# A change to a kernel

A Trainium2 kernel in raw Bass. Each change is traced through the code before it is run; then its result is given, and at the end why.

## The inputs

From the reference program:

~~~python
kernel_name = 'mk_decoder_preln_d1_seqx_r4_f5f559'
~~~

The reference program's inputs, by name, type and shape:

~~~text
x: float32 [4, 512, 512]
ctx_2048: float32 [4, 512, 512]
L0_attn_Wq: float32 [512, 2048]
L0_attn_bq: float32 [2048]
L0_attn_Wk: float32 [512, 2048]
L0_attn_bk: float32 [2048]
L0_attn_Wv: float32 [512, 2048]
L0_attn_bv: float32 [2048]
L0_attn_Wo: float32 [2048, 512]
L0_attn_bo: float32 [512]
L0_xattn_gamma: float32 []
L0_ffn_w1: float32 [1365, 512]
L0_ffn_w3: float32 [1365, 512]
L0_ffn_w2: float32 [512, 1365]
~~~

## The kernel

This version passes the check below. Parts that the changes do not touch are left out, as marked.

~~~python
from contextlib import ExitStack
import concourse.bass as bass
from concourse import mybir
F32 = mybir.dt.float32
F32R = mybir.dt.float32r
I32 = mybir.dt.int32
ACT = mybir.ActivationFunctionType
ALU = mybir.AluOpType
AX = mybir.AxisListType.X
P = 128
B, T, C = 4, 512, 512
CK = C // P
TJ = T // P
NH, HG = 16, 4
GROUPS = NH // HG
PB = 2
PASSES = B // PB
EPS = 1e-5
SCALE_A = float(P) ** -0.5
XH, XD = 8, 64
SCALE_X = float(XD) ** -0.5
HID = int(2 * C * 4 / 3)
HC = -(-HID // P)
HP = HC * P
SHIFT = 0.125
WP = 105
WS = HID * C // WP // GROUPS
assert WP * WS * GROUPS == HID * C
RING_A, RING_B, RING_C = 4, 2, 2
A_TILES = PB * CK + 2 * GROUPS * PB * CK
B_TILES = PB * CK + GROUPS * PB * CK
C_TILES = 4 * GROUPS + GROUPS * PB * HG
MV = 2 * GROUPS * PB * CK
W_LOADS = 2 * GROUPS
def newton_rsqrt(dve, link, y, tmp, v):
    link(dve.tensor_scalar(v, v, EPS, None, ALU.add))
    link(dve.tensor_scalar(tmp.bitcast(I32), v.bitcast(I32), 1, None, ALU.logical_shift_right))
    link(dve.tensor_scalar(y.bitcast(I32), tmp.bitcast(I32), -1.0, float(0x5F3759DF), ALU.mult, ALU.add))
    for _ in range(4):
        link(dve.tensor_tensor(tmp, y, y, ALU.mult))
        link(dve.tensor_tensor(tmp, tmp, v, ALU.mult))
        link(dve.tensor_scalar(tmp, tmp, -0.5, 1.5, ALU.mult, ALU.add))
        link(dve.tensor_tensor(y, y, tmp, ALU.mult))
def three_passes(pe, out, wh, wl, xh, xl, start, stop):
    pe.matmul(out, wh, xh, start=start, stop=False)
    pe.matmul(out, wh, xl, start=False, stop=False)
    return pe.matmul(out, wl, xh, start=False, stop=stop)
def decoder_block(nc, x, ctx, wa, wb, wq_t, bq_col, bkv, bo, gamma, w1t, w3t, w2t, out):
    x1_dram = nc.dram_tensor("x1_scratch", [B, T, C], F32, kind="Internal").ap()
    stat_dram = nc.dram_tensor("stat_scratch", [B, T, 2], F32, kind="Internal").ap()
    beta_dram = nc.dram_tensor("beta_scratch", [W_LOADS, HG * P], F32, kind="Internal").ap()
    wq_dram = [nc.dram_tensor(f"ternary_scratch{w}", list(v.shape), F32, kind="Internal").ap()
# ... lines 53 to 56 left out
    with stack:
        def sem(name):
            return stack.enter_context(nc.semaphore(name))
# ... lines 60 to 73 left out
        ident = stack.enter_context(nc.sbuf_tensor("ident", [P, P], F32))
        wsum = stack.enter_context(nc.sbuf_tensor("wsum", [P, 3, GROUPS], F32))
        wmean = stack.enter_context(nc.sbuf_tensor("wmean", [P, 3], F32))
        wthr = stack.enter_context(nc.sbuf_tensor("wthr", [P, 2, 3], F32))
        wscale = stack.enter_context(nc.sbuf_tensor("wscale", [P, 1], F32))
        bank = [stack.enter_context(nc.psum_tensor(f"bank{i}", [P, 512], F32)) for i in range(8)]
        CREDIT = {"dve": ("y", "u0_free", "u1_free", "w_q"), "act": ("w_abs",), "pool": ("gl2",), "sp": ("w_stored",)}
        def credit(eng, name):
            for c in CREDIT[name]:
                eng.sem_inc(s[c], 1)
        def gate(eng, name):
            eng.sem_inc(s["gate_" + name], 1)
        mem_a = ExitStack()
        def sa(name, shape, dt=F32):
            return mem_a.enter_context(nc.sbuf_tensor(name, shape, dt))
        mem_w = ExitStack()
        wraw = mem_w.enter_context(nc.sbuf_tensor("wraw", [WP, 3, WS], F32))
        wlow = mem_w.enter_context(nc.sbuf_tensor("wlow", [WP, WS], F32))
# ... lines 92 to 118 left out
        def a_bank(u):
            return bank[u % RING_A]
        def b_bank(u):
            return bank[RING_A + u % RING_B]
        def c_bank(u):
            return bank[RING_A + RING_B + u % RING_C]
        def a_xt(p, u):
            return A_TILES * p + u
        def a_m(p, g, u):
            return g * 8 + (A_TILES * p + PB * CK + u)
        def a_v(p, g, u):
            return g * 8 + (A_TILES * p + PB * CK + GROUPS * 8 + u)
        def b_g(p, u):
            return B_TILES * p + u
        def b_z(p, g, u):
            return g * 8 + (B_TILES * p + PB * CK + u)
        def c_s(p, g, pr):
            return g * 4 + (C_TILES * p + pr)
        def c_t(p, g, pr):
            return g * 4 + (C_TILES * p + 2 + pr)
        def c_out(p, g, u):
            return g * 8 + (C_TILES * p + 4 * GROUPS + u)
        def mv_m(p, g, u):
            return g * 8 + (MV * p + u)
        def mv_v(p, g, u):
            return g * 8 + (MV * p + GROUPS * 8 + u)
        def load_of(p, k):
            return k + W_LOADS * p
        def wait_bank(eng, free, index, ring):
            if isinstance(index, int) and index < ring:
                return
            eng.wait_ge(s[free], index - (ring - 1))
        def last_step(p, k):
            return p == PASSES - 1 and isinstance(k, int) and k == W_LOADS - 1
        mem_b = ExitStack()
        def sb(name, shape, dt=F32):
            return mem_b.enter_context(nc.sbuf_tensor(name, shape, dt))
# ... lines 156 to 159 left out
        pxh, pxl = sb("pxh", [P, CK, C], F32R), sb("pxl", [P, CK, C], F32R)
        pe_x = sb("pe_x", [P, 4, C])
# ... lines 162 to 165 left out
        vts = sb("vts", [P, 4, CK, P], F32R)
        x2 = sb("x2", [P, TJ, C])
        x2res = sb("x2res", [P, TJ, C])
        x3f = sb("x3f", [P, C])
        th, uu, gf = sb("th", [P, T]), sb("uu", [P, T]), sb("gf", [P, T])
        stx = sb("stx", [P, XH, 2])
        xmx, xrs, xri = sb("xmx", [P, 4]), sb("xrs", [P, 4]), sb("xri", [P, 4])
        gam = sb("gam", [P, 1])
        bst_b, mv_b = sb("bst_b", [P, TJ, 6]), sb("mv_b", [P, TJ, 2])
        rstd_b, ntmp_b, nvar_b = sb("rstd_b", [P, TJ]), sb("ntmp_b", [P, TJ]), sb("nvar_b", [P, TJ])
        mem_b.close()
        s_bank, t_bank, r_bank, u_bank = bank[0:2], bank[2:4], bank[4], bank[5:7]
        y_bank = [bank[7], bank[5]]
        S_TILES = 4 * XH
        T_TILES = XH + 4 * XH + TJ
        U_PIECES = 2 * HC
        LINK_B = 2 + 1 + 19
        def t_v(b, h):
            return b * T_TILES + (5 * h - 4 if h else 0)
        def t_p(b, h, q):
            return b * T_TILES + (5 * (h + 1) - 3 + q if h < XH - 1 else 5 * XH - 4 + q)
        def t_x3(b, t):
            return b * T_TILES + (XH + 4 * XH + t)
        def pieces(h, q):
            n = 4 * h + q
            return range(U_PIECES * n // S_TILES, U_PIECES * (n + 1) // S_TILES)
        def chunk_rows(i):
            return min(P, HID - P * i)
        def turns(engine_loop, body):
            body(0, None)
            with engine_loop(1, B) as b:
                body(b, b - 1)
            body(None, B - 1)
        def rows(t, b):
            return t[b] if isinstance(b, int) else t[bass.ds(b, 1)].rearrange("a t c -> (a t) c")
        def sp_head(sp, b, h):
            slot, n = h % 2, b * XH + h
            if h >= 2 or not isinstance(b, int):
                sp.wait_ge(s["ql"], n - 1)
                gate(sp, "sp")
                sp.wait_ge(s["t_ready"], t_v(b, h - 2) + 1 if h >= 2 else t_v(b - 1, XH - 2 + h) + 1)
            for half in range(2):
                part = slice(XD * half, XD * (half + 1))
                sp.dma_start(x1d[part, slot, :], rows(x1_dram, b)[XD * h:XD * (h + 1), :]).then_inc(s[f"x1d_in{slot}"], 16)
                sp.dma_start(kd[part, slot, :], rows(ctx, b)[XD * h:XD * (h + 1), :]).then_inc(s[f"kd_in{slot}"], 16)
        def sp_stats(sp, b):
            if not isinstance(b, int):
                sp.wait_ge(s["xq"], b * XH)
            for half in range(2):
                sp.dma_start(stx[XD * half:XD * (half + 1)], rows(stat_dram, b).rearrange("(h p) c -> p h c", p=XD)).then_inc(s["st_in"], 16)
        def sp_turn(sp, b, f):
            if b is not None:
                sp_stats(sp, b)
                sp_head(sp, b, 0)
                sp_head(sp, b, 1)
                if not isinstance(b, int):
                    sp.wait_ge(s["x2_kept"], b * TJ)
                sp.dma_start(x2[:], rows(x1_dram, b).rearrange("(t p) c -> p t c", p=P)).then_inc(s["x2_in"], 16)
                for h in range(2, XH):
                    sp_head(sp, b, h)
            if f is not None:
                for t in range(TJ):
                    sp.wait_ge(s["y"], 1 + f * TJ + (t + 1))
                    sp.dma_start(rows(out, f)[t * P:(t + 1) * P, :], x2res[:, t, :]).then_inc(s["y_out"], 16)
        def stage_b_sp(sp):
            sp.wait_ge(s["x1_out"], 32 * B)
            sp.wait_ge(s["w_stored"], 1 + 48 * GROUPS)
            sp.dma_start(gam[:], gamma.to_broadcast([P, 1])).then_inc(s["gam_in"], 16)
            sp_turn(sp, 0, None)
            for w in range(2):
                sp.dma_start(w13[:, w].bitcast(F32), wq_dram[w].rearrange("(c p) n -> p c n", p=P)).then_inc(s["w_in"], 16)
            full = HC - 1
            sp.dma_start(w2[:, 0:full, :].bitcast(F32), wq_dram[2][0:full * P, :].rearrange("(c p) n -> p c n", p=P)).then_inc(s["w_in"], 16)
            sp.dma_start(w2[0:chunk_rows(full), full, :].bitcast(F32), wq_dram[2][full * P:HID, :]).then_inc(s["w_in"], 16)
            with sp.Fori(1, B) as b:
                sp_turn(sp, b, b - 1)
            sp_turn(sp, None, B - 1)
            sp.wait_ge(s["y_out"], 16 * TJ * B)
            sp.wait_ge(s["gate_dve"], B)
            sp.wait_ge(s["gate_pool"], B * S_TILES)
            sp.wait_ge(s["gate_sp"], 1)
        def pe_vt(pe, b, h):
            pe.wait_ge(s[f"kd_in{h % 2}"], b * 128 + 32 * (h // 2 + 1))
            pe_wait(pe, "t_free", t_v(b, h), 2)
            tb = t_bank[(5 * h - 4 if h else 0) % 2]
            for c in range(CK):
                mm = pe.transpose(tb[:, c * P:(c + 1) * P], kd[:, h % 2, c * P:(c + 1) * P], ident[:])
            mm.then_inc(s["t_ready"], 1)
        def pe_wait(pe, free, index, ring):
            if not isinstance(index, int) or index >= ring:
                pe.wait_ge(s[free], index - (ring - 1))
        def pe_pt(pe, b, h, q):
            pe.wait_ge(s["xpn"], b * S_TILES + (4 * h + q + 1))
            pe_wait(pe, "t_free", t_p(b, h, q), 2)
            tb = t_bank[t_p(0, h, q) % 2]
            for c in range(CK):
                mm = pe.transpose(tb[:, c * P:(c + 1) * P], pe_x[:, q, c * P:(c + 1) * P], ident[:])
            mm.then_inc(s["t_ready"], 1)
        def pe_sx(pe, b, h, q):
            if q == 0:
                pe.wait_ge(s["ql"], b * XH + (h + 1))
                pe.wait_ge(s["kl"], b * XH + (h + 1))
            pe_wait(pe, "s_free", b * S_TILES + (4 * h + q), 2)
            lhs = qst[:, h % 2, q * P:(q + 1) * P]
            pe.matmul(s_bank[q % 2][:], lhs, kh[:, h % 2, :], start=True, stop=False)
            pe.matmul(s_bank[q % 2][:], lhs, kl[:, h % 2, :], start=False, stop=True).then_inc(s["s_ready"], 1)
        def pe_ret(pe, b, h):
            n = b * XH + h
            pe.wait_ge(s["t_free"], t_p(b, h, 3) + 1)
            pe_wait(pe, "r_free", n, 1)
            for c in range(CK):
                lhs = vts[:, h % 4, c, :]
                pe.matmul(r_bank[:], lhs, pxh[:, c, :], start=c == 0, stop=False)
                mm = pe.matmul(r_bank[:], lhs, pxl[:, c, :], start=False, stop=c == CK - 1)
            mm.then_inc(s["r_ready"], 1)
        def pe_up(pe, f, piece):
            i, w = piece // 2, piece % 2
            m = chunk_rows(i)
            if piece == 0:
                pe.wait_ge(s["t_free"], t_x3(f, TJ))
                pe.wait_ge(s["y"], 1 + f * TJ)
            pe.wait_ge(s[f"u{w}_free"], 1 + f * HC + i)
            for c in range(CK):
                lhs = w13[:, w, c, i * P:i * P + m]
                pe.matmul(u_bank[w][0:m, :], lhs, x3h[:, c, :], start=c == 0, stop=False)
                mm = pe.matmul(u_bank[w][0:m, :], lhs, x3l[:, c, :], start=False, stop=c == CK - 1)
            mm.then_inc(s[f"u{w}_ready"], 1)
        def pe_down(pe, f, t):
            pe.wait_ge(s["gl2"], 1 + f * HC + HC)
            if t >= 2:
                pe.wait_ge(s["y"], 1 + f * TJ + (t - 1))
            if t == 1:
                pe.wait_ge(s["u0_free"], 1 + f * HC + HC)
            for i in range(HC):
                k = chunk_rows(i)
                pe.matmul(y_bank[t % 2][:], gth[0:k, i, t * P:(t + 1) * P], w2[0:k, i, :], start=i == 0, stop=False)
                mm = pe.matmul(y_bank[t % 2][:], gtl[0:k, i, t * P:(t + 1) * P], w2[0:k, i, :], start=False, stop=i == HC - 1)
            mm.then_inc(s["y_ready"], 1)
        def pe_x3(pe, b, t):
            pe.wait_ge(s["x3n"], b * TJ + (t + 1))
            pe_wait(pe, "t_free", t_x3(b, t), 2)
            tb = t_bank[t_x3(0, t) % 2]
            for c in range(CK):
                mm = pe.transpose(tb[:, c * P:(c + 1) * P], x3f[:, c * P:(c + 1) * P], ident[:])
            mm.then_inc(s["t_ready"], 1)
        def pe_turn(pe, b, f):
            for h in range(XH):
                if b is not None:
                    pe_vt(pe, b, h)
                    if h >= 2:
                        pe_ret(pe, b, h - 2)
                for q in range(4):
                    if b is not None:
                        if h:
                            pe_pt(pe, b, h - 1, q)
                        pe_sx(pe, b, h, q)
                    if f is not None:
                        for piece in pieces(h, q):
                            pe_up(pe, f, piece)
            if b is not None:
                pe_ret(pe, b, XH - 2)
                for q in range(4):
                    pe_pt(pe, b, XH - 1, q)
            if f is not None:
                pe_down(pe, f, 0)
            if b is not None:
                pe_ret(pe, b, XH - 1)
            if f is not None:
                for t in range(1, TJ):
                    pe_down(pe, f, t)
            if b is not None:
                for t in range(TJ):
                    pe_x3(pe, b, t)
        def stage_b_pe(pe):
            pe.wait_ge(s["x1_out"], 32 * B)
            pe_turn(pe, 0, None)
            pe.wait_ge(s["w_in"], 64)
            with pe.Fori(1, B) as b:
                pe_turn(pe, b, b - 1)
            pe_turn(pe, None, B - 1)
        def act_prep(act, b, h):
            n, slot = b * XH + h, h % 2
            act.wait_ge(s[f"kd_in{slot}"], b * 128 + 32 * (h // 2 + 1))
            if h >= 2:
                act.wait_ge(s["s_ready"], b * S_TILES + 4 * (h - 1))
            elif not isinstance(b, int):
                act.wait_ge(s["s_ready"], b * S_TILES + 4 * (h - 1))
            act.activation(kh[:, slot, :], kd[:, slot, :], ACT.Copy).then_inc(s["kh"], 1)
            act.wait_ge(s["xq"], n + 1)
            act.activation(qst[:, slot, :], x1d[:, slot, :], ACT.Copy).then_inc(s["qh"], 1)
        def act_vt(act, b, h):
            tb = t_bank[(5 * h - 4 if h else 0) % 2][:].rearrange("p (c n) -> p c n", n=P)
            act.wait_ge(s["t_ready"], t_v(b, h) + 1)
            act.activation(vts[:, h % 4, :, 0:XD], tb[:, :, 0:XD], ACT.Copy).then_inc(s["vth"], 1)
        def act_px(act, b, h, q):
            tb = t_bank[t_p(0, h, q) % 2][:].rearrange("p (c n) -> p c n", n=P)
            act.wait_ge(s["t_ready"], t_p(b, h, q) + 1)
            act.activation(pxh[:, :, q * P:(q + 1) * P], tb, ACT.Copy).then_inc(s["pxh"], 1)
        def act_exp(act, b, h, q):
            act.wait_ge(s["xmx"], b * S_TILES + (4 * h + q + 1))
            act.activation(pe_x[:, q, :], s_bank[q % 2][:], ACT.Exp, bias=xmx[:, q:q + 1],
                           accum_out=xrs[:, q:q + 1]).then_inc(s["s_free"], 1)
        def act_up(act, f, piece):
            i, w = piece // 2, piece % 2
            m = chunk_rows(i)
            n = f * HC + i
            if w == 0:
                act.wait_ge(s["u0_ready"], n + 1)
                act.wait_ge(s["u0_free"], 1 + n)
                act.activation(th[0:m, :], u_bank[0][0:m, :], ACT.Tanh, scale=wthr[0:m, 0, 0:1]).then_inc(s["tanh"], 1)
            else:
                act.wait_ge(s["u1_free"], 1 + n + 1)
                act.activation(gth[0:m, i, :], gf[0:m, :], ACT.Copy).then_inc(s["gh2"], 1)
        def act_turn(act, b, f):
            if b is not None:
                act_prep(act, b, 0)
            for h in range(XH):
                if b is not None:
                    if h + 1 < XH:
                        act_prep(act, b, h + 1)
                    act_vt(act, b, h)
                for q in range(4):
                    if b is not None:
                        if h:
                            act_px(act, b, h - 1, q)
                        act_exp(act, b, h, q)
                    if f is not None:
                        for piece in pieces(h, q):
                            act_up(act, f, piece)
            if b is not None:
                for q in range(4):
                    act_px(act, b, XH - 1, q)
            if b is not None:
                for t in range(TJ):
                    tb = t_bank[t_x3(0, t) % 2][:].rearrange("p (c n) -> p c n", n=P)
                    act.wait_ge(s["t_ready"], t_x3(b, t) + 1)
                    act.activation(x3h[:, :, t * P:(t + 1) * P], tb, ACT.Copy).then_inc(s["x3h"], 1)
                for t in range(TJ):
                    if f is not None:
                        act.wait_ge(s["y_out"], f * (16 * TJ) + 16 * TJ)
                    act.wait_ge(s["x3n"], b * TJ + TJ)
                    act.activation(x2res[:, t, :], x2[:, t, :], ACT.Copy).then_inc(s["x2_kept"], 1)
        def stage_b_act(act):
            act.wait_ge(s["x1_out"], 32 * B)
            turns(act.Fori, lambda b, f: act_turn(act, b, f))
        def dve_q(dve, b, h):
            n, slot = b * XH + h, h % 2
            dve.wait_ge(s[f"x1d_in{slot}"], b * 128 + 32 * (h // 2 + 1))
            if h == 0:
                dve.wait_ge(s["st_in"], b * 32 + 32)
            dve.tensor_scalar(x1d[:, slot, :], x1d[:, slot, :], stx[:, h, 0:1], stx[:, h, 1:2],
                              ALU.subtract, ALU.mult).then_inc(s["xq"], 1)
        def dve_vt(dve, b, h):
            tb = t_bank[(5 * h - 4 if h else 0) % 2][:].rearrange("p (c n) -> p c n", n=P)
            dve.wait_ge(s["vth"], b * XH + (h + 1))
            dve.tensor_tensor(vts[:, h % 4, :, XD:P], tb[:, :, XD:P], vts[:, h % 4, :, 0:XD].bitcast(F32),
                              ALU.subtract).then_inc(s["t_free"], 1)
        def dve_px(dve, b, h, q):
            tb = t_bank[t_p(0, h, q) % 2][:].rearrange("p (c n) -> p c n", n=P)
            dve.wait_ge(s["pxh"], b * S_TILES + (4 * h + q + 1))
            dve.tensor_tensor(pxl[:, :, q * P:(q + 1) * P], tb, pxh[:, :, q * P:(q + 1) * P].bitcast(F32),
                              ALU.subtract).then_inc(s["t_free"], 1)
        def dve_max(dve, b, h, q):
            dve.wait_ge(s["s_ready"], b * S_TILES + (4 * h + q + 1))
            dve.reduce_max(xmx[:, q:q + 1], s_bank[q % 2][:], axis=AX, negate=True).then_inc(s["xmx"], 1)
        def dve_rinv(dve, b, h, q):
            dve.wait_ge(s["s_free"], b * S_TILES + (4 * h + q + 1))
            dve.reciprocal(xri[:, q:q + 1], xrs[:, q:q + 1]).then_inc(s["xrinv"], 1)
        def dve_ret(dve, b, h):
            n = b * XH + h
            rows_ = slice(XD * (h % 2), XD * (h % 2) + XD)
            dve.wait_ge(s["r_ready"], n + 1)
            dst = x2[rows_, h // 2, :]
            if h == 0:
                dve.wait_ge(s["x2_in"], b * 16 + 16)
            dve.tensor_tensor(dst, dst, r_bank[0:XD, :], ALU.add).then_inc(s["r_half"], 1)
            dve.wait_ge(s["r_half"], n + 1)
            dve.tensor_tensor(dst, dst, r_bank[XD:P, :], ALU.add).then_inc(s["r_free"], 1)
        def dve_up(dve, f, piece):
            i, w = piece // 2, piece % 2
            m = chunk_rows(i)
            n = f * HC + i
            if w == 0:
                dve.wait_ge(s["tanh"], n + 1)
                dve.scalar_tensor_tensor(uu[0:m, :], th[0:m, :], 1.0, u_bank[0][0:m, :], ALU.add, ALU.mult).then_inc(s["u0_free"], 1)
            else:
                dve.wait_ge(s["u1_ready"], n + 1)
                dve.wait_ge(s["u0_free"], 1 + n + 1)
                dve.wait_ge(s["gl2"], 1 + n)
                dve.scalar_tensor_tensor(gf[0:m, :], uu[0:m, :], wscale[0:m, 0:1], u_bank[1][0:m, :], ALU.mult, ALU.mult).then_inc(s["u1_free"], 1)
        def dve_y(dve, f, t):
            dve.wait_ge(s["y_ready"], f * TJ + (t + 1))
            if t == 0:
                dve.wait_ge(s["x2_kept"], f * TJ + TJ)
            dve.scalar_tensor_tensor(x2res[:, t, :], y_bank[t % 2][:], wmean[:, 2:3], x2res[:, t, :],
                                     ALU.mult, ALU.add).then_inc(s["y"], 1)
        def dve_x3(dve, b, count):
            def link(ins):
                count[0] += 1
                ins.then_inc(s["link_b"], 1)
                dve.wait_ge(s["link_b"], b * LINK_B + count[0])
            dve.wait_ge(s["r_free"], b * XH + XH)
            for t in range(TJ):
                i = dve.bn_stats(bst_b[:, t, :], x2[:, t, :])
            link(i)
            gate(dve, "dve")
            for t in range(TJ):
                i = dve.bn_aggr(mv_b[:, t, :], bst_b[:, t, :])
            link(i)
            link(dve.tensor_copy(nvar_b[:], mv_b[:, :, 1]))
            newton_rsqrt(dve, link, rstd_b[:], ntmp_b[:], nvar_b[:])
            assert count[0] == LINK_B, count
        def dve_x3n(dve, b, t):
            if t or not isinstance(b, int):
                dve.wait_ge(s["t_ready"], t_x3(b, t) if t else t_x3(b - 1, TJ))
            dve.tensor_scalar(x3f[:], x2[:, t, :], mv_b[:, t, 0:1], rstd_b[:, t:t + 1], ALU.subtract, ALU.mult).then_inc(s["x3n"], 1)
        def dve_x3l(dve, b, t):
            tb = t_bank[t_x3(0, t) % 2][:].rearrange("p (c n) -> p c n", n=P)
            dve.wait_ge(s["x3h"], b * TJ + (t + 1))
            dve.tensor_tensor(x3l[:, :, t * P:(t + 1) * P], tb, x3h[:, :, t * P:(t + 1) * P].bitcast(F32),
                              ALU.subtract).then_inc(s["t_free"], 1)
        def dve_turn(dve, b, f):
            if b is not None:
                dve_q(dve, b, 0)
            for h in range(XH):
                if b is not None:
                    if h + 1 < XH:
                        dve_q(dve, b, h + 1)
                    dve_vt(dve, b, h)
                    if h >= 2:
                        dve_ret(dve, b, h - 2)
                for q in range(4):
                    if b is not None:
                        if h:
                            dve_px(dve, b, h - 1, q)
                        dve_max(dve, b, h, q)
                        if q:
                            dve_rinv(dve, b, h, q - 1)
                    if f is not None:
                        for piece in pieces(h, q):
                            dve_up(dve, f, piece)
                if b is not None:
                    dve_rinv(dve, b, h, 3)
            if b is not None:
                dve_ret(dve, b, XH - 2)
                for q in range(4):
                    dve_px(dve, b, XH - 1, q)
            if f is not None:
                dve_y(dve, f, 0)
            if b is not None:
                dve_ret(dve, b, XH - 1)
                dve_x3(dve, b, [0])
                dve_x3n(dve, b, 0)
            if f is not None:
                for t in range(1, TJ):
                    dve_y(dve, f, t)
            if b is not None:
                for t in range(TJ):
                    if t:
                        dve_x3n(dve, b, t)
                    dve_x3l(dve, b, t)
        def stage_b_dve(dve):
            dve.wait_ge(s["x1_out"], 32 * B)
            turns(dve.Fori, lambda b, f: dve_turn(dve, b, f))
        def pool_prep(pool, b, h):
            n, slot = b * XH + h, h % 2
            pool.wait_ge(s["kh"], n + 1)
            pool.tensor_tensor(kl[:, slot, :], kd[:, slot, :], kh[:, slot, :].bitcast(F32), ALU.subtract).then_inc(s["kl"], 1)
            pool.wait_ge(s["qh"], n + 1)
            pool.wait_ge(s["kl"], n + 1)
            pool.tensor_tensor(qst[XD:P, slot, :], x1d[XD:P, slot, :], qst[XD:P, slot, :].bitcast(F32), ALU.subtract).then_inc(s["ql"], 1)
            pool.wait_ge(s["ql"], n + 1)
        def pool_prob(pool, b, h, q):
            pool.wait_ge(s["xrinv"], b * S_TILES + (4 * h + q + 1))
            gate(pool, "pool")
            pool.tensor_scalar(pe_x[:, q, :], pe_x[:, q, :], xri[:, q:q + 1], gam[:], ALU.mult, ALU.mult).then_inc(s["xpn"], 1)
        def pool_up(pool, f, piece):
            i, w = piece // 2, piece % 2
            if w:
                m = chunk_rows(i)
                pool.wait_ge(s["gh2"], f * HC + (i + 1))
                pool.tensor_tensor(gtl[0:m, i, :], gf[0:m, :], gth[0:m, i, :].bitcast(F32), ALU.subtract).then_inc(s["gl2"], 1)
        def pool_turn(pool, b, f):
            if b is not None:
                pool_prep(pool, b, 0)
            for h in range(XH):
                if b is not None and h + 1 < XH:
                    pool_prep(pool, b, h + 1)
                for q in range(4):
                    if b is not None and q:
                        pool_prob(pool, b, h, q - 1)
                    if f is not None:
                        for piece in pieces(h, q):
                            pool_up(pool, f, piece)
                if b is not None:
                    pool_prob(pool, b, h, 3)
        def stage_b_pool(pool):
            pool.wait_ge(s["x1_out"], 32 * B)
            pool.wait_ge(s["gam_in"], 16)
            turns(pool.Fori, lambda b, f: pool_turn(pool, b, f))
        def sp_raw_b(sp, p, k):
            sp.wait_ge(s["wbl"], CK * load_of(p, k))
            sp.dma_start(raw_b[:], wb[bass.ds(k, 1)].rearrange("a (c p) n -> (a p) c n", p=P)
                         if not isinstance(k, int) else wb[k].rearrange("(c p) n -> p c n", p=P)
                         ).then_inc(s["raw_b"], 16)
# ... lines 571 to 579 left out
        def sp_bkv(sp, p, k):
            sp.wait_ge(s["tmp"], 8 * load_of(p, k))
            row = bkv[k:k + 1, :] if isinstance(k, int) else bkv[bass.ds(k, 1), :]
            sp.dma_start(bkv_bc[:], row.to_broadcast([P, 512])).then_inc(s["bkv_in"], 16)
        def sp_step(sp, p, k):
            sp_raw_b(sp, p, k)
            sp_raw_a(sp, p, k)
            sp_bkv(sp, p, k)
        def sp_weights(sp, p, g):
            sp.wait_ge(s["a_ready"], a_m(p, GROUPS - 1, 8))
            if p == 0:
                sp.wait_ge(s["w_abs"], 1 + g * 3)
            else:
                sp.wait_ge(s["w_q"], 1 + g * 3)
                gate(sp, "sp")
                sp.wait_ge(s["w_stored"], 1 + g * 48)
            for w in range(3):
                sp.dma_start(wraw[:, w, :], w_flat[w][:, bass.ds(g * WS, WS)]).then_inc(s["w_raw"], 16)
            if p == 1:
                for w in range(3):
                    sp.wait_ge(s["w_q"], 1 + g * 3 + (w + 1))
                    sp.dma_start(wq_flat[w][:, bass.ds(g * WS, WS)], wraw[:, w, :]).then_inc(s["w_stored"], 16)
        def sp_x(sp, b):
            if b >= PB:
                sp.wait_ge(s["x1_out"], 32 * (b - PB + 1))
            sp.dma_start(xacc[:, b % PB], x[b].rearrange("(p j) c -> p j c", j=TJ)).then_inc(s[f"x_in{b % PB}"], 16)
        def sp_x1_store(sp, p, i):
            b = PB * p + i
            sp.wait_ge(s["x1_ready"], b + 1)
            sp.dma_start(x1_dram[b].rearrange("(p j) c -> p j c", j=TJ), xacc[:, i]).then_inc(s["x1_out"], 16)
            sp.dma_start(stat_dram[b].rearrange("(p j) c -> p j c", j=TJ), stat[:, i]).then_inc(s["x1_out"], 16)
# ... lines 611 to 650 left out
        def pe_norm(pe, p):
            for i in range(PB):
                n = PB * TJ * p + TJ * i
                pe.wait_ge(s["xn"], n + TJ)
                for c in range(CK):
                    u = CK * i + c
                    wait_bank(pe, "a_free", a_xt(p, u), RING_A)
                    for j in range(TJ):
                        mm = pe.transpose(a_bank(u)[:, j * P:(j + 1) * P], xnf[:, j, c * P:(c + 1) * P], ident[:])
                    mm.then_inc(s["a_ready"], 1)
                for c in range(CK):
                    u = CK * i + c
# ... lines 663 to 781 left out
        def act_split_b(act, p, k, used, count):
            if used:
                act.wait_ge(s[used], count)
            act.wait_ge(s["raw_b"], load_of(p, k) * 16 + 16)
            for c in range(CK):
                act.activation(wbh[:, c, :], raw_b[:, c, :], ACT.Copy).then_inc(s["wbh"], 1)
        def act_split_a(act, p, k, used, count):
            if used:
                act.wait_ge(s[used], count)
            for c in range(CK):
                act.wait_ge(s["beta_add"], load_of(p, k) * CK + (c + 1))
                act.activation(wah[:, c, :], raw_a[:, c, :], ACT.Copy).then_inc(s["wah"], 1)
# ... lines 794 to 822 left out
            def v_high(i):
                for j in range(TJ):
                    u = TJ * i + j
                    act.wait_ge(s["tmp"], mv_v(p, g, u + 1))
                    act.activation(vh[:, j, :], tmp[:, u % 2, :], ACT.Copy).then_inc(s["mvh"], 1)
            def z_high(i):
                for h in range(HG):
                    u = HG * i + h
                    act.wait_ge(s["b_ready"], b_z(p, g, u + 1))
                    act.activation(zh[:, h, :], b_bank(u)[:], ACT.Copy).then_inc(s["gzh"], 1)
# ... lines 833 to 845 left out
        def nxt(p, k):
            if isinstance(k, int) and k == W_LOADS - 1:
                return p + 1, 0
            return p, k + 1
# ... lines 850 to 867 left out
        def make_link(dve, name, chain):
            def link(ins):
                chain[0] += 1
                ins.then_inc(s[name], 1)
                dve.wait_ge(s[name], chain[0])
            return link
# ... lines 874 to 920 left out
        def dve_beta_add(dve, p, k):
            dve.wait_ge(s["raw_a"], load_of(p, k) * 32 + (16 * GROUPS + 32))
            for c in range(CK):
                dve.tensor_tensor(raw_a[:, c, :], raw_a[:, c, :], beta_bc[:], ALU.add).then_inc(s["beta_add"], 1)
# ... lines 925 to 951 left out
        def dve_release(dve, u, p, g, mv):
            dve.wait_ge(s["tmp"], mv(p, g, u + 1))
            dve.sem_inc(s["a_free"], 1)
# ... lines 955 to 987 left out
        def dve_weight_sums(dve):
            dve.wait_ge(s["w_abs"], 1 + 3 * GROUPS)
            dve.reduce_sum(wmean[:], wsum[:], axis=AX).then_inc(s["w_sum"], 1)
# ... lines 991 to 1050 left out
        def pool_low(pool, dst, slot, index):
            pool.wait_ge(s["mvh"], index + 1)
            high, low = dst
            pool.tensor_tensor(low, tmp[:, slot, :], high.bitcast(F32), ALU.subtract).then_inc(s["mvl"], 1)
# ... lines 1055 to 1093 left out
def kernel(x, ctx_2048, L0_attn_Wq, L0_attn_bq, L0_attn_Wk, L0_attn_bk, L0_attn_Wv, L0_attn_bv, L0_attn_Wo, L0_attn_bo,
# ... lines 1095 to 1098 left out
    D = np.asarray(L0_attn_Wq).shape[0]
    def by_group(w):
        return np.asarray(w).reshape(D, P, NH // GROUPS, GROUPS).transpose(3, 0, 2, 1).reshape(GROUPS, D, HG * P)
    def bias_by_group(b):
        return np.asarray(b).reshape(P, NH // GROUPS, GROUPS).transpose(2, 1, 0).reshape(GROUPS, HG * P)
# ... lines 1104 to 1116 left out
    args = [nc.dram_tensor("in_" + k, v.shape, mybir.dt.from_np(v.dtype), kind="ExternalInput").ap() for k, v in arrays.items()]
    out = nc.dram_tensor("out_0", (B, T, C), F32, kind="ExternalOutput").ap()
# ... lines 1119 to 1122 left out
~~~

## The check

Each version is built for the chip and then run in the instruction-level simulator with its race detector on. The run must end, and the outputs must be finite and agree with the reference within bounds. A version can fail by a data race, a semaphore race, a deadlock, NaN or inf, wrong values, a read of memory that it has not written, or a refusal by the build. The simulator fills memory that was never written with NaN and refuses most reads of bytes that still belong to an earlier tile. The race detector takes semaphore waits and drains, with what follows from them, as order. Queue order serves between TensorE's matmuls and transposes, except in the row-tile case below; on another engine it does not order a compute instruction's write after an earlier compute instruction's read, whatever the distance. It also counts as data races, when nothing orders them, two engines on one PSUM bank and 32-partition quadrant, reads included; two matmuls from different row tiles of one tiling mode into one bank and quadrant; and two Pool instructions in which different Q7 cores both read or both write the same 16 partitions, the cores being counted from each operand's start partition. A wait on an engine's compute instruction covers its earlier compute instructions. Most reads of SBUF or PSUM bytes last written under another tensor's name are refused, padding included.

## Change 1, to the kernel above

~~~diff
--- before.py
+++ after.py
@@ -32,6 +32,7 @@
 C_TILES = 4 * GROUPS + GROUPS * PB * HG
 MV = 2 * GROUPS * PB * CK
 W_LOADS = 2 * GROUPS
+TANH_LAG, GATE_LAG = 1, 2
 def newton_rsqrt(dve, link, y, tmp, v):
     link(dve.tensor_scalar(v, v, EPS, None, ALU.add))
     link(dve.tensor_scalar(tmp.bitcast(I32), v.bitcast(I32), 1, None, ALU.logical_shift_right))
@@ -77,7 +78,7 @@
         wthr = stack.enter_context(nc.sbuf_tensor("wthr", [P, 2, 3], F32))
         wscale = stack.enter_context(nc.sbuf_tensor("wscale", [P, 1], F32))
         bank = [stack.enter_context(nc.psum_tensor(f"bank{i}", [P, 512], F32)) for i in range(8)]
-        CREDIT = {"dve": ("y", "u0_free", "u1_free", "w_q"), "act": ("w_abs",), "pool": ("gl2",), "sp": ("w_stored",)}
+        CREDIT = {"dve": ("y", "u0_free", "u1_free", "w_q"), "act": ("w_abs",), "pool": ("gl2",), "sp": ("w_stored", "y_out")}
         def credit(eng, name):
             for c in CREDIT[name]:
                 eng.sem_inc(s[c], 1)
@@ -166,7 +167,6 @@
         vts = sb("vts", [P, 4, CK, P], F32R)
         x2 = sb("x2", [P, TJ, C])
         x2res = sb("x2res", [P, TJ, C])
-        x3f = sb("x3f", [P, C])
         th, uu, gf = sb("th", [P, T]), sb("uu", [P, T]), sb("gf", [P, T])
         stx = sb("stx", [P, XH, 2])
         xmx, xrs, xri = sb("xmx", [P, 4]), sb("xrs", [P, 4]), sb("xri", [P, 4])
@@ -186,8 +186,9 @@
             return b * T_TILES + (5 * (h + 1) - 3 + q if h < XH - 1 else 5 * XH - 4 + q)
         def t_x3(b, t):
             return b * T_TILES + (XH + 4 * XH + t)
-        def pieces(h, q):
-            n = 4 * h + q
+        def pieces(n):
+            if n < 0 or n >= S_TILES:
+                return range(0)
             return range(U_PIECES * n // S_TILES, U_PIECES * (n + 1) // S_TILES)
         def chunk_rows(i):
             return min(P, HID - P * i)
@@ -200,7 +201,7 @@
             return t[b] if isinstance(b, int) else t[bass.ds(b, 1)].rearrange("a t c -> (a t) c")
         def sp_head(sp, b, h):
             slot, n = h % 2, b * XH + h
-            if h >= 2 or not isinstance(b, int):
+            if h >= 2 or not isinstance(b, int) or b > 0:
                 sp.wait_ge(s["ql"], n - 1)
                 gate(sp, "sp")
                 sp.wait_ge(s["t_ready"], t_v(b, h - 2) + 1 if h >= 2 else t_v(b - 1, XH - 2 + h) + 1)
@@ -209,38 +210,41 @@
                 sp.dma_start(x1d[part, slot, :], rows(x1_dram, b)[XD * h:XD * (h + 1), :]).then_inc(s[f"x1d_in{slot}"], 16)
                 sp.dma_start(kd[part, slot, :], rows(ctx, b)[XD * h:XD * (h + 1), :]).then_inc(s[f"kd_in{slot}"], 16)
         def sp_stats(sp, b):
-            if not isinstance(b, int):
+            if not isinstance(b, int) or b > 0:
                 sp.wait_ge(s["xq"], b * XH)
             for half in range(2):
                 sp.dma_start(stx[XD * half:XD * (half + 1)], rows(stat_dram, b).rearrange("(h p) c -> p h c", p=XD)).then_inc(s["st_in"], 16)
-        def sp_turn(sp, b, f):
+        def sp_rows(sp, b, f):
             if b is not None:
                 sp_stats(sp, b)
                 sp_head(sp, b, 0)
                 sp_head(sp, b, 1)
-                if not isinstance(b, int):
+            if f is not None:
+                for t in range(TJ):
+                    sp.wait_ge(s["y"], 1 + f * TJ + (t + 1))
+                    sp.dma_start(rows(out, f)[t * P:(t + 1) * P, :], x2res[:, t, :]).then_inc(s["y_out"], 16)
+            if b is not None:
+                if not isinstance(b, int) or b > 0:
                     sp.wait_ge(s["x2_kept"], b * TJ)
                 sp.dma_start(x2[:], rows(x1_dram, b).rearrange("(t p) c -> p t c", p=P)).then_inc(s["x2_in"], 16)
                 for h in range(2, XH):
                     sp_head(sp, b, h)
-            if f is not None:
-                for t in range(TJ):
-                    sp.wait_ge(s["y"], 1 + f * TJ + (t + 1))
-                    sp.dma_start(rows(out, f)[t * P:(t + 1) * P, :], x2res[:, t, :]).then_inc(s["y_out"], 16)
         def stage_b_sp(sp):
             sp.wait_ge(s["x1_out"], 32 * B)
             sp.wait_ge(s["w_stored"], 1 + 48 * GROUPS)
             sp.dma_start(gam[:], gamma.to_broadcast([P, 1])).then_inc(s["gam_in"], 16)
-            sp_turn(sp, 0, None)
+            sp_rows(sp, 0, None)
             for w in range(2):
                 sp.dma_start(w13[:, w].bitcast(F32), wq_dram[w].rearrange("(c p) n -> p c n", p=P)).then_inc(s["w_in"], 16)
             full = HC - 1
             sp.dma_start(w2[:, 0:full, :].bitcast(F32), wq_dram[2][0:full * P, :].rearrange("(c p) n -> p c n", p=P)).then_inc(s["w_in"], 16)
             sp.dma_start(w2[0:chunk_rows(full), full, :].bitcast(F32), wq_dram[2][full * P:HID, :]).then_inc(s["w_in"], 16)
-            with sp.Fori(1, B) as b:
-                sp_turn(sp, b, b - 1)
-            sp_turn(sp, None, B - 1)
-            sp.wait_ge(s["y_out"], 16 * TJ * B)
+            sp_rows(sp, 1, None)
+            with sp.Fori(2, B) as b:
+                sp_rows(sp, b, b - 2)
+            sp_rows(sp, None, B - 2)
+            sp_rows(sp, None, B - 1)
+            sp.wait_ge(s["y_out"], 1 + 16 * TJ * B)
             sp.wait_ge(s["gate_dve"], B)
             sp.wait_ge(s["gate_pool"], B * S_TILES)
             sp.wait_ge(s["gate_sp"], 1)
@@ -269,14 +273,16 @@
             lhs = qst[:, h % 2, q * P:(q + 1) * P]
             pe.matmul(s_bank[q % 2][:], lhs, kh[:, h % 2, :], start=True, stop=False)
             pe.matmul(s_bank[q % 2][:], lhs, kl[:, h % 2, :], start=False, stop=True).then_inc(s["s_ready"], 1)
-        def pe_ret(pe, b, h):
+        def pe_ret(pe, b, h, half):
             n = b * XH + h
-            pe.wait_ge(s["t_free"], t_p(b, h, 3) + 1)
-            pe_wait(pe, "r_free", n, 1)
+            pe.wait_ge(s["t_free"], t_p(b, h, 2 * half + 1) + 1)
+            if half == 0:
+                pe_wait(pe, "r_free", n, 1)
+            cols = slice(2 * P * half, 2 * P * (half + 1))
             for c in range(CK):
                 lhs = vts[:, h % 4, c, :]
-                pe.matmul(r_bank[:], lhs, pxh[:, c, :], start=c == 0, stop=False)
-                mm = pe.matmul(r_bank[:], lhs, pxl[:, c, :], start=False, stop=c == CK - 1)
+                pe.matmul(r_bank[:, cols], lhs, pxh[:, c, cols], start=c == 0, stop=False)
+                mm = pe.matmul(r_bank[:, cols], lhs, pxl[:, c, cols], start=False, stop=c == CK - 1)
             mm.then_inc(s["r_ready"], 1)
         def pe_up(pe, f, piece):
             i, w = piece // 2, piece % 2
@@ -306,35 +312,44 @@
             pe_wait(pe, "t_free", t_x3(b, t), 2)
             tb = t_bank[t_x3(0, t) % 2]
             for c in range(CK):
-                mm = pe.transpose(tb[:, c * P:(c + 1) * P], x3f[:, c * P:(c + 1) * P], ident[:])
+                mm = pe.transpose(tb[:, c * P:(c + 1) * P], pe_x[:, t, c * P:(c + 1) * P], ident[:])
             mm.then_inc(s["t_ready"], 1)
         def pe_turn(pe, b, f):
             for h in range(XH):
-                if b is not None:
-                    pe_vt(pe, b, h)
-                    if h >= 2:
-                        pe_ret(pe, b, h - 2)
                 for q in range(4):
                     if b is not None:
+                        if q == 0:
+                            pe_vt(pe, b, h)
+                        pe_sx(pe, b, h, q)
+                        if q == 1 and h >= 2:
+                            pe_ret(pe, b, h - 2, 1)
+                        if q == 3 and h >= 1:
+                            pe_ret(pe, b, h - 1, 0)
                         if h:
                             pe_pt(pe, b, h - 1, q)
-                        pe_sx(pe, b, h, q)
                     if f is not None:
-                        for piece in pieces(h, q):
+                        for piece in pieces(4 * h + q):
                             pe_up(pe, f, piece)
             if b is not None:
-                pe_ret(pe, b, XH - 2)
-                for q in range(4):
+                pe_pt(pe, b, XH - 1, 0)
+                pe_ret(pe, b, XH - 2, 1)
+                for q in range(1, 4):
                     pe_pt(pe, b, XH - 1, q)
             if f is not None:
                 pe_down(pe, f, 0)
             if b is not None:
-                pe_ret(pe, b, XH - 1)
+                pe_ret(pe, b, XH - 1, 0)
+                pe_ret(pe, b, XH - 1, 1)
             if f is not None:
-                for t in range(1, TJ):
+                for t in range(1, TJ - 1):
                     pe_down(pe, f, t)
             if b is not None:
-                for t in range(TJ):
+                pe_x3(pe, b, 0)
+                pe_x3(pe, b, 1)
+            if f is not None:
+                pe_down(pe, f, TJ - 1)
+            if b is not None:
+                for t in range(2, TJ):
                     pe_x3(pe, b, t)
         def stage_b_pe(pe):
             pe.wait_ge(s["x1_out"], 32 * B)
@@ -346,9 +361,7 @@
         def act_prep(act, b, h):
             n, slot = b * XH + h, h % 2
             act.wait_ge(s[f"kd_in{slot}"], b * 128 + 32 * (h // 2 + 1))
-            if h >= 2:
-                act.wait_ge(s["s_ready"], b * S_TILES + 4 * (h - 1))
-            elif not isinstance(b, int):
+            if h >= 2 or not isinstance(b, int) or b > 0:
                 act.wait_ge(s["s_ready"], b * S_TILES + 4 * (h - 1))
             act.activation(kh[:, slot, :], kd[:, slot, :], ACT.Copy).then_inc(s["kh"], 1)
             act.wait_ge(s["xq"], n + 1)
@@ -365,7 +378,7 @@
             act.wait_ge(s["xmx"], b * S_TILES + (4 * h + q + 1))
             act.activation(pe_x[:, q, :], s_bank[q % 2][:], ACT.Exp, bias=xmx[:, q:q + 1],
                            accum_out=xrs[:, q:q + 1]).then_inc(s["s_free"], 1)
-        def act_up(act, f, piece):
+        def act_tanh(act, f, piece):
             i, w = piece // 2, piece % 2
             m = chunk_rows(i)
             n = f * HC + i
@@ -373,38 +386,50 @@
                 act.wait_ge(s["u0_ready"], n + 1)
                 act.wait_ge(s["u0_free"], 1 + n)
                 act.activation(th[0:m, :], u_bank[0][0:m, :], ACT.Tanh, scale=wthr[0:m, 0, 0:1]).then_inc(s["tanh"], 1)
-            else:
-                act.wait_ge(s["u1_free"], 1 + n + 1)
+        def act_gate(act, f, piece):
+            i, w = piece // 2, piece % 2
+            m = chunk_rows(i)
+            if w:
+                act.wait_ge(s["u1_free"], 1 + f * HC + i + 1)
                 act.activation(gth[0:m, i, :], gf[0:m, :], ACT.Copy).then_inc(s["gh2"], 1)
+        def act_keep(act, f, t):
+            act.wait_ge(s["x3n"], (f + 1) * TJ)
+            act.wait_ge(s["y_out"], 1 + f * (16 * TJ))
+            act.activation(x2res[:, t, :], x2[:, t, :], ACT.Copy).then_inc(s["x2_kept"], 1)
         def act_turn(act, b, f):
             if b is not None:
                 act_prep(act, b, 0)
-            for h in range(XH):
+            for n in range(S_TILES):
+                h, q = n // 4, n % 4
+                if f is not None:
+                    for piece in pieces(n - TANH_LAG):
+                        act_tanh(act, f, piece)
                 if b is not None:
-                    if h + 1 < XH:
+                    if q == 0:
+                        act_vt(act, b, h)
+                    if h:
+                        act_px(act, b, h - 1, q)
+                    act_exp(act, b, h, q)
+                    if q == 0 and h + 1 < XH:
                         act_prep(act, b, h + 1)
-                    act_vt(act, b, h)
-                for q in range(4):
-                    if b is not None:
-                        if h:
-                            act_px(act, b, h - 1, q)
-                        act_exp(act, b, h, q)
-                    if f is not None:
-                        for piece in pieces(h, q):
-                            act_up(act, f, piece)
+                if f is not None:
+                    if n < TJ:
+                        act_keep(act, f, n)
+                    for piece in pieces(n - GATE_LAG):
+                        act_gate(act, f, piece)
+            if f is not None:
+                for n in range(S_TILES, S_TILES + GATE_LAG):
+                    for piece in pieces(n - TANH_LAG):
+                        act_tanh(act, f, piece)
+                    for piece in pieces(n - GATE_LAG):
+                        act_gate(act, f, piece)
             if b is not None:
                 for q in range(4):
                     act_px(act, b, XH - 1, q)
-            if b is not None:
                 for t in range(TJ):
                     tb = t_bank[t_x3(0, t) % 2][:].rearrange("p (c n) -> p c n", n=P)
                     act.wait_ge(s["t_ready"], t_x3(b, t) + 1)
                     act.activation(x3h[:, :, t * P:(t + 1) * P], tb, ACT.Copy).then_inc(s["x3h"], 1)
-                for t in range(TJ):
-                    if f is not None:
-                        act.wait_ge(s["y_out"], f * (16 * TJ) + 16 * TJ)
-                    act.wait_ge(s["x3n"], b * TJ + TJ)
-                    act.activation(x2res[:, t, :], x2[:, t, :], ACT.Copy).then_inc(s["x2_kept"], 1)
         def stage_b_act(act):
             act.wait_ge(s["x1_out"], 32 * B)
             turns(act.Fori, lambda b, f: act_turn(act, b, f))
@@ -434,19 +459,23 @@
         def dve_ret(dve, b, h):
             n = b * XH + h
             rows_ = slice(XD * (h % 2), XD * (h % 2) + XD)
-            dve.wait_ge(s["r_ready"], n + 1)
+            dve.wait_ge(s["r_ready"], 2 * n + 2)
             dst = x2[rows_, h // 2, :]
             if h == 0:
                 dve.wait_ge(s["x2_in"], b * 16 + 16)
             dve.tensor_tensor(dst, dst, r_bank[0:XD, :], ALU.add).then_inc(s["r_half"], 1)
             dve.wait_ge(s["r_half"], n + 1)
             dve.tensor_tensor(dst, dst, r_bank[XD:P, :], ALU.add).then_inc(s["r_free"], 1)
+        def dve_moments(dve, b, t):
+            dve.wait_ge(s["r_free"], b * XH + 2 * (t + 1))
+            dve.bn_stats(bst_b[:, t, :], x2[:, t, :])
         def dve_up(dve, f, piece):
             i, w = piece // 2, piece % 2
             m = chunk_rows(i)
             n = f * HC + i
             if w == 0:
                 dve.wait_ge(s["tanh"], n + 1)
+                dve.wait_ge(s["u1_free"], 1 + n)
                 dve.scalar_tensor_tensor(uu[0:m, :], th[0:m, :], 1.0, u_bank[0][0:m, :], ALU.add, ALU.mult).then_inc(s["u0_free"], 1)
             else:
                 dve.wait_ge(s["u1_ready"], n + 1)
@@ -465,7 +494,7 @@
                 ins.then_inc(s["link_b"], 1)
                 dve.wait_ge(s["link_b"], b * LINK_B + count[0])
             dve.wait_ge(s["r_free"], b * XH + XH)
-            for t in range(TJ):
+            for t in range(TJ - 1, TJ):
                 i = dve.bn_stats(bst_b[:, t, :], x2[:, t, :])
             link(i)
             gate(dve, "dve")
@@ -476,9 +505,8 @@
             newton_rsqrt(dve, link, rstd_b[:], ntmp_b[:], nvar_b[:])
             assert count[0] == LINK_B, count
         def dve_x3n(dve, b, t):
-            if t or not isinstance(b, int):
-                dve.wait_ge(s["t_ready"], t_x3(b, t) if t else t_x3(b - 1, TJ))
-            dve.tensor_scalar(x3f[:], x2[:, t, :], mv_b[:, t, 0:1], rstd_b[:, t:t + 1], ALU.subtract, ALU.mult).then_inc(s["x3n"], 1)
+            dve.wait_ge(s["t_ready"], t_x3(b, 0))
+            dve.tensor_scalar(pe_x[:, t, :], x2[:, t, :], mv_b[:, t, 0:1], rstd_b[:, t:t + 1], ALU.subtract, ALU.mult).then_inc(s["x3n"], 1)
         def dve_x3l(dve, b, t):
             tb = t_bank[t_x3(0, t) % 2][:].rearrange("p (c n) -> p c n", n=P)
             dve.wait_ge(s["x3h"], b * TJ + (t + 1))
@@ -487,42 +515,54 @@
         def dve_turn(dve, b, f):
             if b is not None:
                 dve_q(dve, b, 0)
-            for h in range(XH):
+            for n in range(S_TILES):
+                h, q = n // 4, n % 4
                 if b is not None:
-                    if h + 1 < XH:
+                    if q == 0:
+                        dve_vt(dve, b, h)
+                    dve_max(dve, b, h, q)
+                if f is not None:
+                    for piece in pieces(n - TANH_LAG):
+                        dve_up(dve, f, piece)
+                if b is not None:
+                    if h:
+                        dve_px(dve, b, h - 1, q)
+                    if n:
+                        dve_rinv(dve, b, (n - 1) // 4, (n - 1) % 4)
+                    if q == 0 and h + 1 < XH:
                         dve_q(dve, b, h + 1)
-                    dve_vt(dve, b, h)
-                    if h >= 2:
+                    if q == 2 and h >= 2:
                         dve_ret(dve, b, h - 2)
-                for q in range(4):
-                    if b is not None:
-                        if h:
-                            dve_px(dve, b, h - 1, q)
-                        dve_max(dve, b, h, q)
-                        if q:
-                            dve_rinv(dve, b, h, q - 1)
-                    if f is not None:
-                        for piece in pieces(h, q):
-                            dve_up(dve, f, piece)
-                if b is not None:
-                    dve_rinv(dve, b, h, 3)
-            if b is not None:
+                    if q == 0 and h >= 4 and h % 2 == 0:
+                        dve_moments(dve, b, (h - 4) // 2)
+            if f is not None:
+                for n in range(S_TILES, S_TILES + TANH_LAG):
+                    for piece in pieces(n - TANH_LAG):
+                        dve_up(dve, f, piece)
+            if b is not None:
+                dve_rinv(dve, b, XH - 1, 3)
+                dve_px(dve, b, XH - 1, 0)
                 dve_ret(dve, b, XH - 2)
-                for q in range(4):
+                for q in range(1, 4):
                     dve_px(dve, b, XH - 1, q)
+                dve_moments(dve, b, TJ - 2)
             if f is not None:
                 dve_y(dve, f, 0)
             if b is not None:
                 dve_ret(dve, b, XH - 1)
                 dve_x3(dve, b, [0])
-                dve_x3n(dve, b, 0)
+                for t in range(TJ):
+                    dve_x3n(dve, b, t)
             if f is not None:
-                for t in range(1, TJ):
+                for t in range(1, TJ - 1):
                     dve_y(dve, f, t)
             if b is not None:
-                for t in range(TJ):
-                    if t:
-                        dve_x3n(dve, b, t)
+                dve_x3l(dve, b, 0)
+                dve_x3l(dve, b, 1)
+            if f is not None:
+                dve_y(dve, f, TJ - 1)
+            if b is not None:
+                for t in range(2, TJ):
                     dve_x3l(dve, b, t)
         def stage_b_dve(dve):
             dve.wait_ge(s["x1_out"], 32 * B)
@@ -548,17 +588,22 @@
         def pool_turn(pool, b, f):
             if b is not None:
                 pool_prep(pool, b, 0)
-            for h in range(XH):
-                if b is not None and h + 1 < XH:
-                    pool_prep(pool, b, h + 1)
-                for q in range(4):
-                    if b is not None and q:
-                        pool_prob(pool, b, h, q - 1)
-                    if f is not None:
-                        for piece in pieces(h, q):
-                            pool_up(pool, f, piece)
+            for n in range(S_TILES):
+                h, q = n // 4, n % 4
                 if b is not None:
-                    pool_prob(pool, b, h, 3)
+                    if n:
+                        pool_prob(pool, b, (n - 1) // 4, (n - 1) % 4)
+                    if q == 0 and h + 1 < XH:
+                        pool_prep(pool, b, h + 1)
+                if f is not None:
+                    for piece in pieces(n - GATE_LAG):
+                        pool_up(pool, f, piece)
+            if b is not None:
+                pool_prob(pool, b, XH - 1, 3)
+            if f is not None:
+                for n in range(S_TILES, S_TILES + GATE_LAG):
+                    for piece in pieces(n - GATE_LAG):
+                        pool_up(pool, f, piece)
         def stage_b_pool(pool):
             pool.wait_ge(s["x1_out"], 32 * B)
             pool.wait_ge(s["gam_in"], 16)
~~~

### Trace

**Step 1. Hunks in order.**
- `TANH_LAG, GATE_LAG = 1, 2` added. `CREDIT["sp"]` gains `y_out`.
- `x3f` removed. `pieces` takes a flat n and returns an empty range outside 0..31.
- `sp_head`, `sp_stats`: waits also for integer b > 0. `sp_turn` becomes `sp_rows`; stores run two batches late (f = b-2) and stand before the x2 load.
- `pe_ret` split into column halves of `r_bank` (bank 4); `r_ready` now counts twice per head.
- `pe_x3` reads `pe_x[:, t]`; `pe_turn` reordered, x3(0), x3(1) before the last down.
- `act_up` split into `act_tanh`, `act_gate`; `act_keep` moves the x2 to x2res copy into the next turn; `act_prep` moved after exp.
- `dve_ret` waits `2 * n + 2`; `dve_moments` added; `dve_up` gains a `u1_free` wait; `dve_x3n` writes `pe_x`; `dve_turn`, `pool_turn` reordered.

**Step 2. Halved `pe_ret` in one bank.** Half 0 of head h-1 is issued at head h, q = 3; half 1 at head h+1, q = 1. Does the second `start=c == 0` destroy the first half? The Trainium skill's page on PSUM says such a matmul clears written bits over the whole bank and its quadrants, not data. Half 0 has finished all eight matmuls by then, and no later matmul adds to those columns before `dve_ret`. The next head's half 0 waits `r_free` ≥ n. `dve_ret` waits for 2n+2, thus both halves. Data survives.

**Step 3. `pxh`/`pxl` reuse.** Half 0 reads columns 0:256 and waits `t_p(b, h, 1) + 1`; half 1 waits `t_p(b, h, 3) + 1`. Does `act_px(h-1, 0)` overwrite columns still read for h-2? It waits for the transpose pt(h-1,0), at head h, q = 0, behind ret(h-2, 0) of head h-1, q = 3. Columns 256:512 are rewritten after pt(h-1,2), which follows ret(h-2, 1) at q = 1. At the tail, pt(7,0) precedes ret(6,1), but it releases only columns 0:128, whose reader ret(6,0) is earlier. pt(7,2) comes after ret(6,1). DVE's `pxl` writes inherit this through `pxh`. Ordered by PE queue order plus `t_ready`.

**Step 4. `pe_x` as the x3 buffer.** `dve_x3n` waits `t_ready` ≥ 44b+40, which is pt(7,3) finished; exp and Pool's product precede that. `pe_x3(t)` waits x3n ≥ 4b+t+1. Who protects it from the next batch's exp(b+1,0,q), which has no px before it at h = 0? ACT ends turn b with `act.wait_ge(s["t_ready"], t_x3(b, t) + 1)` for each t, so every x3 transpose has read `pe_x`. That line closes it. Both names were F32, and every x3 column is written under `pe_x`.

**Step 5. x2, x2res and the stores.** `act_keep(f)` runs in turn f+1 at n = 0..3 and waits x3n ≥ 4(f+1) and `y_out` ≥ 1+64f. For f = 0 the credit meets it; for f = 1 it needs 65, the four stores of batch 0; for f = 3 it needs 193. Could later stores meet that count? Stores of f need y(f), which needs `x2_kept` ≥ 4f+4, hence keep(f). The counts are exact.
The x2 load of batch b waits `x2_kept` ≥ 4b; keeps waited for x3n, so DVE's earlier x2 reads are covered too. `dve_ret(b,0)` waits `x2_in`.

**Step 6. SP cycle?** `sp_rows(1, None)`: stats wait xq 8, heads 0 and 1, then `x2_kept` ≥ 4. The keeps sit in ACT steps 0..3 of turn 1, which need only heads 0 and 1; prep(2) is at n = 4. Loop b = 2: heads 0, 1 wait ql 15 and 16 from turn 1; stores f = 0 wait y 2..5 from the end of turn 1; `x2_kept` ≥ 8 needs keep(1), needing `y_out` 65, already issued ahead. b = 3 gives `x2_kept` 12 and `y_out` 129. Then f = 2, whose stores feed keep(3), then f = 3; final wait 257 = 1+16·4·4. No cycle.

**Step 7. Lagged pieces.** HC = 11, so 22 pieces over 32 slots: piece 0 at n = 1, piece 10 at 15, piece 19 at 29, piece 20 at 30, piece 21 at 31. Tanh and DVE act at slot+1, gate and Pool at slot+2. DVE's w = 1 piece needs gl2 of the previous i: those slots are 2, 5, 8, …, 29, 31, so Pool reaches the earlier piece at slot-1, or at step 31 for piece 19, while DVE takes piece 21 in its trailing step 32. Pool step 31 needs xrinv of tile 30, issued in DVE step 31. Prob(31) needs rinv(31), after piece 21, which is not waiting for it. ACT's trailing n = 33 gates piece 21. PE's up for the next i needs DVE's up two pieces back, at least one step earlier. No mutual wait. `uu` is rewritten only after `u1_free` ≥ 1+n, met initially by the credit.

**Step 8. Attention steps.** At step 4h: PE vt, sx, pt(h-1,0); the pt wait is t_free ≥ 5h-4, not needing vt(h) freed. DVE issues vt, max, up, px, rinv, then q(h+1); ACT's prep(h+1) is after exp, so xq can arrive. Sx(h+1) waits kl and ql, made in Pool step 4h after prob. Prep's slot overwrite waits `s_ready` for head h-1's four scores, which also covers Pool's kl. Pool's offset-64 operation remains between the kl and ql waits. `xrs` and `xri` reuse is covered by px's `t_ready`, itself behind xpn.

**Step 9. Tail.** DVE: px(7,0), ret(6), px(7,1..3); PE: pt(7,0), ret(6,1), pt(7,1..3). Pt(7,3) needs px(7,1), after ret(6), whose matmul was issued already. Then down(1), down(2), x3(0), x3(1), down(3), x3(2), x3(3) against y1, y2, x3l(0), x3l(1), y3, x3l(2), x3l(3). Down(3) waits y1; x3(2) waits x3l(0). Consistent. Bank 5 is rewritten by down(3) only after y1's read.

**Step 10. Moments.** At h = 4, t = 0 waits r_free 8b+2; h = 6 waits 8b+4; the tail 8b+6; t = 3 is behind 8b+8. Are the three unsignalled bn_stats complete before bn_aggr? The link waits on the last bn_stats, and a wait covers the earlier instructions of that engine. Next batch's overwrite of `bst_b` follows bn_aggr's linked wait; rewriting `mv_b` and `rstd_b` follows x3l's x3h wait, behind x3n. Links remain 2+1+19 = 22.

**Step 11. Unprinted lines.** Where `credit` is called is left out; the old `w_stored` credit took the same call. SBUF shrinks by one tensor.

**Step 12. Weighing.** No fault emerged. The riskiest new access is `pe_x` shared between x3 and the next exp, closed by ACT's `t_ready` waits for x3; next is the second start in `r_bank`, closed by half 0 being complete. The forecast is a pass.

Verdict before the run: it passes the check (chance of passing: 87 in 100).

### Result

The version passed the check.

## Why change 1 passed

A near version failed with a data race:

~~~text
RaceCondition: Single-core race (core 0)
WRITE(uu) without proper synchronization with prior op READ(uu) which is DVE instruction #962, but this WRITE is only synchronized with DVE instructions through #961.
Prior Instruction I-8568 : DVE TensorScalarPtr wait:S[s_gl2]>=R[DVE_tmp_8520] out=[dt.float32@gf_set:[[512, 128], [1, 512]]] in=[dt.float32@uu_set:[[512, 128], [1, 512]], dt.float32@wscale_set:[[1, 128], [1, 1]], dt.float32@bank6_set:[[512, 128], [1, 512]]] op0=AluOpType.mult reverse0=False op1=AluOpType.mult reverse1=False apply_transpose=False is_tensor_scalar_addr=False is_scalar_tensor_tensor=True is_tensor_tensor_scan=False negate_second_output=False  update:S[s_u1_free]++1
[cut]
~~~

From that version to this one:

~~~diff
--- before.py
+++ after.py
@@ -476,4 +476,5 @@
             if w == 0:
                 dve.wait_ge(s["tanh"], n + 1)
+                dve.wait_ge(s["u1_free"], 1 + n)
                 dve.scalar_tensor_tensor(uu[0:m, :], th[0:m, :], 1.0, u_bank[0][0:m, :], ALU.add, ALU.mult).then_inc(s["u0_free"], 1)
             else:
~~~

The weakest place is the single buffer `uu`. The w == 1 branch of `dve_up` reads it into `gf`, and the next w == 0 branch overwrites it, both on DVE. By the check's stated rule, queue order there does not order a write after an earlier read.

In the starting kernel the order came through ACT. `act_up` gated piece 2i-1 after `u1_free`, then ran the tanh of piece 2i, and DVE waited for `tanh`. The lags undo that. Piece 9 falls in slot 14 and piece 10 in slot 15, so in ACT step 16 `act_tanh` for piece 10 precedes `act_gate` for piece 9. Pairs 11/12 through 19/20 behave the same; pairs 1/2 through 7/8 have an empty slot between and stay ordered.

The new `dve.wait_ge(s["u1_free"], 1 + n)` restores the order: the first n readers plus the credit give 1+n.

The near version lacks only that line. Its message names the pair: a write of `uu` against DVE #962, the read with `bank6` that updates `s_u1_free`, ordered only through #961. Which piece this was is not printed. Whether a chip would misbehave without the line was not run; the Trainium skill's VectorE page describes a pipeline flush between ops, but says that a next op that is not held starts earlier.

The trace in hindsight. The forecast was right. Step 7 decided it: "`uu` is rewritten only after `u1_free` ≥ 1+n" is exactly the line that the near version lacks. It did not say that the lags had broken the old order through ACT, and step 12 ranked `pe_x` and `r_bank` as riskier. The slot counts (piece 10 at 15, piece 19 at 29, 21 at 31) recount correctly, as do 44b+40, 65, 193 and 257.



Step 11 left the place of the `credit` call to omitted lines; the `y_out` counts in steps 5 and 6 rest on it, and the pass settles it for the simulator.

To carry over. When a change lags one engine's steps against each other, check each single buffer that another non-Tensor engine reads and then rewrites: the order may have come only through the moved steps, and then needs a wait that covers the read, such as one on the reader's own semaphore, or an explicit drain.
